# A change to a kernel

A Trainium2 kernel in raw Bass. Each change is traced through the code before it is run; then its result is given, and at the end why.

## The inputs

From the reference program:

~~~python
kernel_name = 'mk_decoder_preln_d1_seqx_r4_a85ea0'
~~~

The reference program's inputs, by name, type and shape:

~~~text
x: float32 [16, 128, 256]
ctx_1024: float32 [16, 128, 256]
L0_attn_Wq: float32 [256, 1024]
L0_attn_Wk: float32 [256, 1024]
L0_attn_Wv: float32 [256, 1024]
L0_attn_Wr: float32 [1024, 256]
L0_xattn_w_q: float32 [256, 1024]
L0_xattn_w_k: float32 [256, 1024]
L0_xattn_w_v: float32 [256, 1024]
L0_xattn_w_o: float32 [1024, 256]
L0_ffn_w_in: float32 [1024, 256]
L0_ffn_w_out: float32 [256, 512]
L0_ffn_w1: float32 [1024, 256]
L0_ffn_w2: float32 [8, 256, 512]
L0_ffn_wg: float32 [2, 256]
L0_ffn_we: float32 [8, 256]
L0_ffn_gb: float32 [2]
L0_ffn_eb: float32 [8]
~~~

## The kernel

This version passes the check below. Parts that the changes do not touch are left out, as marked.

~~~python
from contextlib import ExitStack
import concourse.bass as bass
from concourse import mybir
F32 = mybir.dt.float32
F32R = mybir.dt.float32r
ACT = mybir.ActivationFunctionType
ALU = mybir.AluOpType
AX = mybir.AxisListType
P = 128
B, S, D = 16, 128, 256
HEADS, HD = 16, 64
INNER = HEADS * HD
# ... lines 13 to 15 left out
NG = GROUPS + NE
# ... lines 17 to 19 left out
SCALE = HD ** -0.5
LARGE = 3e38
TPG = 4
GT = TPG * P
NGRP = B // TPG
KT = D // P
PAIRS = HEADS // 2
HT = HID // P
CHUNK = KT * INNER
# ... lines 29 to 36 left out
BUFS = 3
HSLOTS = 12
def build(nc, x, ctxT, wq, wk, wv, wr, xq, xk, xv, xr, w1, win, wout, w2, wgate, bgate, out):
    ctx = ExitStack()
    with ctx:
        def sem(name):
            return ctx.enter_context(nc.semaphore(name))
        def sb(name, shape, dt=F32, stack=ctx):
            return stack.enter_context(nc.sbuf_tensor(name, shape, dt))
        def ps(name):
            return ctx.enter_context(nc.psum_tensor(name, [P, 2, 512], F32))
        xres = sb("xres", [P, B, D])
        stage = sb("stage", [P, STAGES, CHUNK])
        ident = sb("ident", [P, P])
        mask = sb("mask", [P, P])
        z = sb("z", [P, TPG, D])
        zhi = sb("zhi", [P, KT, GT], F32R)
        zlo = sb("zlo", [P, KT, GT], F32R)
        bnst = sb("bnst", [P, TPG, 6])
        mv = sb("mv", [P, TPG, 2])
        veps = sb("veps", [P, TPG])
        rstd = sb("rstd", [P, TPG])
        mhalf = sb("mhalf", [P, TPG])
        eps = sb("eps", [P, TPG])
        psS, psW, psT, psA = ps("psS"), ps("psW"), ps("psT"), ps("psA")
        x_first = [sem(f"x_first{t}") for t in range(TPG)]
        x_in = [sem(f"x_in{g}") for g in range(1, NGRP)]
        stage_in = [sem(f"stage_in{k}") for k in range(STAGES)]
        gate_in, ctx_in = sem("gate_in"), sem("ctx_in")
        zeroed, consts, ffn_ones, ffn_consts = sem("zeroed"), sem("consts"), sem("ffn_ones"), sem("ffn_consts")
        w_hi, w_lo, w_lo_pool = sem("w_hi"), sem("w_lo"), sem("w_lo_pool")
        g_hi, g_lo = sem("g_hi"), sem("g_lo")
        c_hi, c_lo = sem("c_hi"), sem("c_lo")
        bn_done, bn_seen, mv_done, eps_done, rstd_done, z_done = (
# ... lines 71 to 77 stand in the diff
            sem("s_mm"), sem("min_done"), sem("exp_done"), sem("recip_done"), sem("prob_done"))
        pT_mm, pT_hi, pT_lo = sem("pT_mm"), sem("pT_hi"), sem("pT_lo")
        oT_mm, oT_hi, oT_lo = sem("oT_mm"), sem("oT_hi"), sem("oT_lo")
        proj_mm, res_done = sem("proj_mm"), sem("res_done")
        gate_mm, gate_biased, gate_T, gate_copied, gate_step, gate_exp = (
            sem("gate_mm"), sem("gate_biased"), sem("gate_T"), sem("gate_copied"), sem("gate_step"), sem("gate_exp"))
        ab_mm, silu_done, h_done, h_hi, h_lo = (
            sem("ab_mm"), sem("silu_done"), sem("h_done"), sem("h_hi"), sem("h_lo"))
        shared_mm, shared_added = sem("shared_mm"), sem("shared_added")
        slots_zero, sel_done, slot_mm, slot_step, slots_known, experts_known, weights_known = (
            sem("slots_zero"), sem("sel_done"), sem("slot_mm"), sem("slot_step"), sem("slots_known"),
            sem("experts_known"), sem("weights_known"))
        scattered = sem("scattered")
        w2_copied, w2_hi, w2_lo, unsel_done = sem("w2_copied"), sem("w2_hi"), sem("w2_lo"), sem("unsel_done")
        w2_in = [sem(f"w2_in{k}") for k in range(HT)]
        hl_in = [sem(f"hl_in{i}") for i in range(LOADS)]
        hT_mm, hT_hi, hT_lo, y_mm, y_copied = sem("hT_mm"), sem("hT_hi"), sem("hT_lo"), sem("y_mm"), sem("y_copied")
        y_out = [sem(f"y_out{i}") for i in range(BUFS)]
        yg_in = [sem(f"yg_in{i}") for i in range(YGS)]
        added, stored = sem("added"), sem("stored")
# ... lines 98 to 106 left out
        def product(o, lhs, rhs, start, stop, **kw):
            (lh, ll), (rh, rl) = lhs, rhs
# ... lines 109 to 120 left out
        def ln_rows(dve, g, row_g):
            dve.wait_ge(rstd_done, g + 1)
            if not (isinstance(g, int) and g == 0):
                dve.wait_ge(zT_mm, g * KT)
            for t in range(TPG):
                nc.vector.tensor_scalar(z[:, t, :], row_tile(row_g, t), mv[:, t, 0:1], rstd[:, t:t + 1],
                                        ALU.subtract, ALU.mult).then_inc(z_done, 1)
# ... lines 128 to 132 left out
        def ln_rows_pool(pool, g, row_g, tiles):
            if 0 in tiles:
                pool.wait_ge(rstd_done, g + 1)
                pool.wait_ge(zT_mm, g * KT)
                pool.sem_inc(rstd_seen, 1)
            for t in tiles:
                nc.gpsimd.tensor_tensor(z[:, t, :], row_tile(row_g, t), mv[:, t, 0:1].broadcast_to([P, D]),
                                        ALU.subtract).then_inc(z_centred, 1)
# ... lines 141 to 144 left out
        def z_transposes(pe, g, banks):
            pe.wait_ge(z_done, (g + 1) * TPG)
            for k in range(KT):
                for t in range(TPG):
                    mm = nc.tensor.transpose(banks[:, k, t * P:(t + 1) * P], z[:, t, k * P:(k + 1) * P], ident[:])
                mm.then_inc(zT_mm, 1)
        def z_split_hi(act, g, banks, hi=None):
            hi = zhi if hi is None else hi
            for k in range(KT):
                act.wait_ge(zT_mm, g * KT + k + 1)
                nc.scalar.activation(hi[:, k, :], banks[:, k, :], ACT.Copy).then_inc(z_hi, 1)
        def z_split_lo(dve, g, banks, split=None):
            hi, lo = split or (zhi, zlo)
            for k in range(KT):
                dve.wait_ge(z_hi, g * KT + k + 1)
                nc.vector.tensor_tensor(lo[:, k, :], banks[:, k, :], hi[:, k, :].bitcast(F32),
                                        ALU.subtract).then_inc(z_lo, 1)
# ... lines 162 to 168 left out
        def gate_logits(pe, g, z_g):
            pe.wait_ge(z_lo, (g + L0 + 1) * KT)
            for k in range(KT):
                mm = product(psW[0:NG, 0, :], (gws[0][:, k, :], gws[1][:, k, :]), (z_g[0][:, k, :], z_g[1][:, k, :]),
                             k == 0, k == KT - 1)
            mm.then_inc(gate_mm, 1)
        def token_half(pair, z_g, t, half, k):
            r, c = slice(t * P, (t + 1) * P), slice(half * HID, (half + 1) * HID)
            return product(pair[:, half, :], (z_g[0][:, k, r], z_g[1][:, k, r]), (w1s[0][:, k, c], w1s[1][:, k, c]),
                           k == 0, k == KT - 1)
        w1s = [sb(f"w1_{n}", [P, KT, 2 * HID], F32R) for n in ("hi", "lo")]
        graw = sb("graw", [P, KT, NG])
        gbias = sb("gbias", [NG, 1])
        gws = [sb(f"gw_{n}", [P, KT, NG], F32R) for n in ("hi", "lo")]
# ... lines 183 to 187 left out
        PIECES += ["win", "wout"]
# ... lines 189 to 199 left out
        def load(sp, n, src):
            if n >= STAGES:
                wait_lo(sp, PIECES[n - STAGES])
            sp.dma_start(piece(n, src.shape), src).then_inc(stage_in[n % STAGES], 16)
        def weights_hi(act, n, dst, scale=1.0):
            act.wait_ge(stage_in[n % STAGES], 16 * (n // STAGES + 1))
            nc.scalar.activation(dst, piece(n, dst.shape), ACT.Copy, scale=scale).then_inc(w_hi, 1)
        def weights_lo(dve, n, dst, hi, scale=1.0):
            dve.wait_ge(w_hi, n + 1)
            nc.vector.scalar_tensor_tensor(dst, piece(n, dst.shape), scale, hi.bitcast(F32),
                                           ALU.mult, ALU.subtract).then_inc(w_lo, 1)
        def weights_lo_pool(pool, n, dst, hi):
            pool.wait_ge(w_hi, n + 1)
            nc.gpsimd.tensor_tensor(dst, piece(n, dst.shape), hi.bitcast(F32), ALU.subtract).then_inc(w_lo_pool, 1)
        def k_rows(w):
            return w.rearrange("(k p) n -> p k n", p=P)
        def chunk(c):
            return stage[:, c // 4, (c % 4) * HID:(c % 4 + 1) * HID]
        H_AT = (6, 7, 8, 9, 10, 11, 0, 1, 2, 3, 4, 5)
        wq_hi = sb("wq_hi", [P, KT, INNER], F32R)
        wq_lo = sb("wq_lo", [P, KT, INNER], F32R)
        att = ExitStack()
        with att:
            def ab(name, shape, dt=F32):
                return sb(name, shape, dt, att)
            wh = [wq_hi] + [ab(f"w{n}_hi", [P, KT, INNER], F32R) for n in "kv"]
            wl = [wq_lo] + [ab(f"w{n}_lo", [P, KT, INNER], F32R) for n in "kv"]
            zero = ab("zero", [P, HID])
            wo_hi = ab("wo_hi", [P, PAIRS, D], F32R)
            wo_lo = ab("wo_lo", [P, PAIRS, D], F32R)
# ... lines 230 to 237 stand in the diff
            psums = ab("psums", [P, TPG * 2])
            rsum = ab("rsum", [P, TPG * 2])
            pT = [ab(f"pT_{n}", [P, 2, GT], F32R) for n in ("hi", "lo")]
            oT = [ab(f"oT_{n}", [P, 2, TPG, P], F32R) for n in ("hi", "lo")]
            Q, K, V = 0, 1, 2
            HC, HP = INNER // 2, PAIRS // 2
            lower, upper = slice(0, HC), slice(HC, INNER)
            def columns(w, src, c, scale):
                return (k_rows(src)[:, :, c], wh[w][:, :, c], wl[w][:, :, c], scale)
            def pair_rows(src, r):
                return (k_rows(src)[:, r, :], wo_hi[:, r, :], wo_lo[:, r, :], 1.0)
            pieces = [columns(Q, wq, lower, -SCALE), columns(K, wk, lower, 1.0), columns(V, wv, lower, 1.0),
                       columns(V, wv, upper, 1.0), columns(Q, wq, upper, -SCALE), pair_rows(wr, slice(0, HP)),
                       columns(K, wk, upper, 1.0), pair_rows(wr, slice(HP, PAIRS))]
            N_SELF = len(pieces)
            pieces += [columns(Q, xq, lower, -SCALE), columns(K, xk, lower, 1.0),
                       columns(V, xv, lower, 1.0), columns(V, xv, upper, 1.0), pair_rows(xr, slice(0, HP)),
                       columns(Q, xq, upper, -SCALE), columns(K, xk, upper, 1.0), pair_rows(xr, slice(HP, PAIRS))]
            N_ATT = len(pieces)
            pieces += [(k_rows(w1)[:, :, c], w1s[0][:, :, c], w1s[1][:, :, c], 1.0) for c in (lower, upper)]
            pieces += [(k_rows(win), wq_hi[:], wq_lo[:], 1.0)]
            late_sources = [k_rows(wout)]
            SWAPS = {(0, 0): ("wq upper", "wr lower"), (0, 1): ("wk upper",), (0, 2): ("wr upper",),
                     (NGRP - 1, 3): ("xq lower",), (NGRP - 1, 4): ("xk lower",), (NGRP - 1, 5): ("xv lower",),
                     (NGRP - 1, 7): ("xv upper",), (NGRP, 0): ("xr lower", "xq upper"), (NGRP, 1): ("xk upper",),
                     (NGRP, 2): ("xr upper",), (2 * NGRP - 1, 3): ("w1 lower",), (2 * NGRP - 1, 5): ("w1 upper",)}
            assert len(pieces) == PIECES.index("wout")
            STEPS = 2 * NGRP * PAIRS
            PEEL = 3
            LN_AT = PEEL
            GATE_AT = (2 * NGRP - 1, 4)
            N_CONST = 4
            head_rows = [slice(h * HD, (h + 1) * HD) for h in range(2)]
            def banks(pair):
                return flat(pair[:]).rearrange("p (b h q) -> p b h q", b=TPG, h=2)
            def swaps(G, j):
                return [(PIECES.index(n), n in BY_POOL) for n in SWAPS.get((G, j), ())] if isinstance(G, int) else []
            block = att.enter_context(nc.Block())
            @block.sync
            def _(sp):
                xv_ = x.rearrange("(g t p) d -> g p t d", p=P, t=TPG)
                for t in range(TPG):
                    sp.dma_start(xres[:, t, :], xv_[0][:, t, :]).then_inc(x_first[t], 16)
                for n in range(STAGES):
                    load(sp, n, pieces[n][0])
                ctx_v = ctxT.rearrange("(k p) t -> p k t", p=P)
                sp.dma_start(graw[:], k_rows(wgate)).then_inc(gate_in, 16)
                sp.dma_start(gbias[:], bgate).then_inc(gate_in, 16)
                for n in range(STAGES, 2 * STAGES):
                    load(sp, n, pieces[n][0])
                for g in range(1, NGRP):
                    sp.dma_start(xres[:, g * TPG:(g + 1) * TPG, :], xv_[g]).then_inc(x_in[g - 1], 16)
                for n in range(2 * STAGES, N_SELF):
                    load(sp, n, pieces[n][0])
# ... lines 292 to 295 left out
                sp.dma_start(craw, ctx_v[:, :, 0:GT]).then_inc(ctx_in, 16)
                for n in range(N_SELF, N_ATT):
                    load(sp, n, pieces[n][0])
                for g in range(1, NGRP):
                    sp.wait_ge(c_lo, g)
                    sp.dma_start(craw, ctx_v[:, :, g * GT:(g + 1) * GT]).then_inc(ctx_in, 16)
                sp.wait_ge(c_lo, NGRP)
                for n in range(N_ATT, len(pieces)):
                    load(sp, n, pieces[n][0])
                load(sp, len(pieces), late_sources[0])
                sp.wait_ge(slots_zero, 16)
            @block.gpsimd
            def _(pool):
# ... lines 309 to 319 left out
                def step(G, j, after):
# ... lines 321 to 327 left out
                    if j == PAIRS - 2 and after == 1:
                        pool.wait_ge(c_hi, G + 2 - NGRP)
                        nc.gpsimd.tensor_tensor(flat(clo[:]), flat(craw), flat(chi[:]).bitcast(F32),
                                                ALU.subtract).then_inc(c_lo, 1)
                    if j == LN_AT:
                        ln_scale(pool, G + 1)
                    if j in (LN_AT + 1, LN_AT + 2):
                        t = (j - LN_AT - 1) * 2
                        ln_rows_pool(pool, G + 1, G + 1 - after * NGRP, range(t, t + 2))
                    for n, by_pool in swaps(G, j):
                        _, hi, lo, _ = pieces[n]
                        if by_pool:
                            weights_lo_pool(pool, n, lo, hi)
# ... lines 341 to 345 left out
                        step(G, j, 0)
                    for j in range(PEEL):
                        step(G + 1, j, 0)
                for j in range(PEEL, PAIRS):
                    step(NGRP - 1, j, 1)
                for j in range(PEEL):
                    step(NGRP, j, 1)
                with pool.Fori(NGRP, 2 * NGRP - 1) as G:
                    for j in range(PEEL, PAIRS):
                        step(G, j, 1)
                    for j in range(PEEL):
                        step(G + 1, j, 1)
                for j in range(PEEL, PAIRS):
                    step(2 * NGRP - 1, j, 2)
            @block.scalar
            def _(act):
                act.preload_act_table(ACT.Exp)
# ... lines 363 to 374 stand in the diff
                def pT_split(s):
                    for i in range(2):
                        act.wait_ge(pT_mm, 2 * s + i - 1)
                        nc.scalar.activation(pT[0][:, i, :], psT[:, i, :], ACT.Copy).then_inc(pT_hi, 1)
                def oT_split(s, parity):
                    act.wait_ge(oT_mm, 2 * s)
                    for h, r in enumerate(head_rows):
                        nc.scalar.activation(oT[0][r, parity, :, :], banks(psT)[r, :, h, :], ACT.Copy).then_inc(oT_hi, 1)
                def step(G, j, after, first=False):
                    s = G * PAIRS + j
                    if not first:
                        pT_split(s)
                    for i in range(2):
                        act.wait_ge(min_done, 2 * s + i + 1)
                        if not first:
                            act.wait_ge(pT_mm, 2 * s + i - 1)
                        for n in range(i * TPG, (i + 1) * TPG):
                            e = nc.scalar.activation(prob[:, n, :], flat(psS[:])[:, n * P:(n + 1) * P], ACT.Exp,
# ... lines 393 to 401 stand in the diff
                        v_split(G, 1, j, 0)
                    if j == PAIRS - 2:
                        z_split_hi(act, G + 1, psW)
                    if j == PAIRS - 1 and after < 2:
                        for t in range(TPG):
                            v_split(G + 1, 0, t, t % 2)
                    for n, _ in swaps(G, j):
                        if n == N_ATT - 1:
                            act.wait_ge(proj_mm, NGRP * PAIRS)
                        _, hi, _, scale = pieces[n]
                        weights_hi(act, n, hi, scale)
                    if isinstance(G, int) and (G, j) == GATE_AT:
                        act.wait_ge(gate_in, 32)
                        nc.scalar.activation(gws[0][:], graw[:], ACT.Copy).then_inc(g_hi, 1)
                def first_hi(n):
                    weights_hi(act, n, pieces[n][1], pieces[n][3])
                first_hi(Q)
# ... lines 419 to 425 stand in the diff
                        first_hi(3)
                step(0, 0, 0, first=True)
                for j in range(1, PEEL):
                    step(0, j, 0)
                with act.Fori(0, NGRP - 1) as G:
                    for j in range(PEEL, PAIRS):
                        step(G, j, 0)
                    for j in range(PEEL):
                        step(G + 1, j, 0)
                for j in range(PEEL, PAIRS):
                    step(NGRP - 1, j, 1)
                for j in range(PEEL):
                    step(NGRP, j, 1)
                with act.Fori(NGRP, 2 * NGRP - 1) as G:
                    for j in range(PEEL, PAIRS):
                        step(G, j, 1)
                    for j in range(PEEL):
                        step(G + 1, j, 1)
                for j in range(PEEL, PAIRS):
                    step(2 * NGRP - 1, j, 2)
                act.preload_act_table(ACT.Silu)
                pT_split(STEPS)
                act.wait_ge(qk_mm, 2 * STEPS)
                weights_hi(act, N_ATT + 2, wq_hi[:])
# ... lines 450 to 461 stand in the diff
                    nc.vector.tensor_tensor(v[1][:, t, c], psW[:, bank, :], v[0][:, t, c].bitcast(F32),
                                            ALU.subtract).then_inc(v_lo, 1)
                def pT_split(s):
                    for i in range(2):
                        dve.wait_ge(pT_hi, 2 * s + i - 1)
                        nc.vector.tensor_tensor(pT[1][:, i, :], psT[:, i, :], pT[0][:, i, :].bitcast(F32),
                                                ALU.subtract).then_inc(pT_lo, 1)
                def oT_split(s, parity):
                    for h, r in enumerate(head_rows):
                        dve.wait_ge(oT_hi, 2 * s - 1 + h)
                        nc.vector.tensor_tensor(oT[1][r, parity, :, :], banks(psT)[r, :, h, :],
                                                oT[0][r, parity, :, :].bitcast(F32), ALU.subtract).then_inc(oT_lo, 1)
                def step(G, j, after, causal=True, first=False, sub=0):
                    s = G * PAIRS + j
                    row_g = G + 1 - after * NGRP
                    for i in range(2):
                        dve.wait_ge(s_mm, 2 * s + i + 1)
                        r = slice(i * TPG, (i + 1) * TPG)
                        if causal:
                            dve.sem_inc(s_seen, 1)
                            for n in range(TPG):
                                sc = psS[:, i, n * P:(n + 1) * P]
                                m = nc.vector.tensor_tensor_reduce(sc, sc, mask[:], 1.0, LARGE, ALU.add, ALU.min,
                                                                   nmin[:, i * TPG + n:i * TPG + n + 1])
                        else:
                            m = nc.vector.tensor_reduce(nmin[:, r], psS[:, i, :].rearrange("p (n k) -> p n k", k=P),
                                                        AX.X, ALU.min)
                        m.then_inc(min_done, 1)
                    if not first:
                        pT_split(s)
                    if j == LN_AT:
                        if after:
                            dve.wait_ge(res_done, (G + 2 - NGRP if isinstance(G, int) else NGRP) + 1)
                        ln_stats(dve, G + 1, row_g)
                    for i in range(2):
                        dve.wait_ge(exp_done, 2 * s + i + 1)
# ... lines 498 to 504 stand in the diff
                        residual(dve, G - 1, sub)
                    if j < TPG:
                        v_split(G, 1, j, 0)
                    if j == PAIRS - 2:
                        z_split_lo(dve, G + 1, psW)
                    if j == PAIRS - 1 and after < 2:
                        for t in range(TPG):
                            v_split(G + 1, 0, t, t % 2)
                    for n, by_pool in swaps(G, j):
                        _, hi, lo, scale = pieces[n]
                        if not by_pool:
                            weights_lo(dve, n, lo, hi, scale)
                    if isinstance(G, int) and (G, j) == GATE_AT:
                        dve.wait_ge(g_hi, 1)
                        nc.vector.tensor_tensor(gws[1][:], graw[:], gws[0][:].bitcast(F32),
                                                ALU.subtract).then_inc(g_lo, 1)
                def first_lo(n):
                    weights_lo(dve, n, pieces[n][2], pieces[n][1], pieces[n][3])
                dve.sem_inc(res_done, 1)
                ln_stats(dve, 0, 0, x_first)
                ln_rows(dve, 0, 0)
                first_lo(Q)
# ... lines 527 to 533 stand in the diff
                        first_lo(3)
                step(0, 0, 0, first=True)
                for j in range(1, PEEL):
                    step(0, j, 0)
                for g in range(1, NGRP):
                    dve.wait_ge(x_in[g - 1], 16)
                with dve.Fori(0, NGRP - 1) as G:
                    for j in range(PEEL, PAIRS):
                        step(G, j, 0)
                    for j in range(PEEL):
                        step(G + 1, j, 0)
                for j in range(PEEL, PAIRS):
                    step(NGRP - 1, j, 1)
                for j in range(PEEL):
                    step(NGRP, j, 1, causal=False)
                with dve.Fori(NGRP, 2 * NGRP - 1) as G:
                    for j in range(PEEL, PAIRS):
                        step(G, j, 1, causal=False)
                    for j in range(PEEL):
                        step(G + 1, j, 1, causal=False, sub=1)
                for j in range(PEEL, PAIRS):
                    step(2 * NGRP - 1, j, 2, causal=False)
                pT_split(STEPS)
                weights_lo(dve, N_ATT + 2, wq_lo[:], wq_hi[:])
                oT_split(STEPS, 1)
            @block.tensor
            def _(pe):
                pe.wait_ge(consts, N_CONST)
                for _ in range(WARM):
                    nc.tensor.matmul(psA[:, 0, 0:P], ident[:], ident[:], start=True, stop=True)
                def qk_project(sub, G, j):
                    jj = j % PAIRS
                    sources = [(zhi, zlo), (chi, clo) if sub == 1 else (zhi, zlo)]
                    if jj == 0:
                        g = G + j // PAIRS
                    half = "lower" if jj < HP else "upper"
                    if jj % HP == 0:
                        wait_lo(pe, f"{'wx'[sub]}q {half}")
                    if j == 1:
                        pe.wait_ge(v_lo, G * 2 * TPG + TPG)
                    elif 2 <= j <= TPG + 1:
                        pe.wait_ge(v_lo, G * 2 * TPG + TPG + j - 1)
                    for n, (hi, lo) in enumerate(sources):
                        if n == K and jj % HP == 0:
                            wait_lo(pe, f"{'wx'[sub]}k {half}")
                            if sub == 1 and jj == 0:
                                pe.wait_ge(c_lo, g + 1 - NGRP)
                        for k in range(KT):
                            if n == Q and jj == 0:
                                pe.wait_ge(z_lo, g * KT + k + 1)
                            c = slice(jj * P, (jj + 1) * P)
                            mm = product(psW[:, n, :], (wh[n][:, k, c], wl[n][:, k, c]), (hi[:, k, :], lo[:, k, :]),
                                         k == 0, k == KT - 1)
                        mm.then_inc(qk_mm, 1)
                def v_project(sub, half, t, bank):
                    hi, lo = (chi, clo) if sub == 1 else (zhi, zlo)
                    c = slice(half * HC, (half + 1) * HC)
                    r = slice(t * P, (t + 1) * P)
                    for k in range(KT):
                        mm = product(psW[:, bank, :], (hi[:, k, r], lo[:, k, r]), (wh[V][:, k, c], wl[V][:, k, c]),
                                     k == 0, k == KT - 1)
                    mm.then_inc(v_mm, 1)
                def v_first_half(sub, G):
# ... lines 597 to 620 stand in the diff
                        if not first and i == 0:
                            pe.wait_ge(oT_lo, 2 * s - 2)
                        for n in range(TPG):
                            mm = nc.tensor.transpose(psT[:, i, n * P:(n + 1) * P], prob[:, i * TPG + n, :], ident[:])
                        mm.then_inc(pT_mm, 1)
                def weighted_values(s, j):
                    c = slice(j * P, (j + 1) * P)
                    pe.wait_ge(pT_lo, 2 * s)
                    for i in range(2):
                        for b in (2 * i, 2 * i + 1):
                            r = slice((b % 2) * D, (b % 2 + 1) * D)
                            keys = slice(b * P, (b + 1) * P)
                            mm = product(psT[:, i, r], tuple(t[:, b, c] for t in v), tuple(t[:, :, keys] for t in pT),
                                         True, True, skip_group_check=True)
                        mm.then_inc(oT_mm, 1)
                def out_project(j, parity):
                    for t in range(TPG):
                        mm = product(psA[:, t // 2, (t % 2) * D:(t % 2 + 1) * D], tuple(o[:, parity, t, :] for o in oT),
                                     (wo_hi[:, j, :], wo_lo[:, j, :]), j == 0 and t % 2 == 0, j == PAIRS - 1,
                                     skip_group_check=True)
                    mm.then_inc(proj_mm, 1)
                def step(sub, G, j, after, depth=2):
# ... lines 643 to 648 left out
                    elif after < 2:
                        qk_project(after, G, j + 1)
                    else:
                        pe.wait_ge(gate_in, 32)
                        pe.wait_ge(g_lo, 1)
                        gate_logits(pe, 0, (zhi, zlo))
                    if depth > 0:
                        if j == 1:
                            pe.wait_ge(v_lo, G * 2 * TPG + TPG)
                        if j == HP + 1:
                            pe.wait_ge(v_lo, G * 2 * TPG + 2 * TPG)
                        weighted_values(s, (j - 1) % PAIRS)
                    if depth > 1:
                        if j == 2:
                            pe.wait_ge(res_done, G + 1)
                            wait_lo(pe, f"{'wx'[sub]}r lower")
                        if j == HP + 2:
# ... lines 666 to 678 stand in the diff
                z_transposes(pe, 0, psW)
                qk_project(0, 0, 0)
                v_first_half(0, 0)
                step(0, 0, 0, 0, depth=0)
                for j in range(1, PEEL):
                    step(0, 0, j, 0, depth=min(j, 2))
                with pe.Fori(0, NGRP - 1) as G:
                    for j in range(PEEL, PAIRS):
                        step(0, G, j, 0)
                    for j in range(PEEL):
                        step(0, G + 1, j, 0)
                for j in range(PEEL, PAIRS):
                    step(0, NGRP - 1, j, 1)
                for j in range(PEEL):
                    step(1, NGRP, j, 1)
                with pe.Fori(NGRP, 2 * NGRP - 1) as G:
                    for j in range(PEEL, PAIRS):
# ... lines 696 to 701 left out
                out_project(PAIRS - 2, 0)
                wait_lo(pe, "w1 lower")
                wait_lo(pe, "w1 upper")
                pe.wait_ge(exp_done, 2 * STEPS)
                for k in range(KT):
                    token_half(psS, (zhi, zlo), 0, 0, k)
                weighted_values(STEPS, PAIRS - 1)
                for k in range(KT):
                    mm = token_half(psS, (zhi, zlo), 0, 1, k)
                mm.then_inc(ab_mm, 1)
                pe.wait_ge(oT_lo, 2 * STEPS)
                out_project(PAIRS - 1, 1)
        ffn = ExitStack()
        with ffn:
            def fb(name, shape, dt=F32):
                return sb(name, shape, dt, ffn)
            def hi_lo(name, shape):
                return fb(f"{name}_hi", shape, F32R), fb(f"{name}_lo", shape, F32R)
            wouts = hi_lo("wout", [P, HT, D])
            w2s = hi_lo("w2", [P, HT, NE * D])
            wins = (wq_hi, wq_lo)
            zs = [(zhi, zlo), hi_lo("z1", [P, KT, GT]), hi_lo("z2", [P, KT, GT]), (zhi, zlo)]
            hids = hi_lo("hid", [P, HT, GT])
            silu = fb("silu", [P, 2, GT])
            logitsT = fb("logitsT", [NG, GT])
            logits = fb("logits", [P, B, NG])
            probs = fb("probs", [P, B, NG])
            gmax = fb("gmax", [P, B])
            emax = fb("emax", [P, B, GROUPS])
            gsum = fb("gsum", [P, B])
            esum = fb("esum", [P, B, GROUPS])
            chosen = fb("chosen", [P, B, GROUPS])
            picked = fb("picked", [P, B, GROUPS])
            coef = fb("coef", [P, B, GROUPS])
            above = fb("above", [P, HID])
            ties = fb("ties", [P, HID])
            rank = fb("rank", [P, B, NE])
            wse = fb("wse", [P, B, NE])
            sel = fb("sel", [P, B, NE], F32R)
            unsel = fb("unsel", [P, B, NE])
            earlier = fb("earlier", [P, NE, NE])
# ... lines 743 to 767 left out
            slots_ps = psW[:, 0, 0:(B + 1) * NE].rearrange("p (t e) -> p t e", e=NE)
            ABS = [psS, psT]
            T_BANKS = [psS[:, 0, :], psS[:, 1, :], psW[:, 0, :]]
            Y_BANKS = [psT[:, 0, 0:D], psT[:, 1, 0:D], psW[:, 1, 0:D]]
# ... lines 772 to 783 left out
            W2_PARTS = [(k, slice(c * INNER, (c + 1) * INNER)) for k in range(HT) for c in range(2)]
# ... lines 785 to 849 left out
            def _(act):
# ... lines 851 to 858 left out
                def split(name):
# ... lines 860 to 863 left out
                    nc.scalar.activation(hids[0][:, m, :], silu[:, u % 2, :], ACT.Copy).then_inc(h_hi, 1)
                def w2_hi_part(i):
                    k, c = W2_PARTS[i]
                    act.wait_ge(w2_in[k], 16)
                    nc.scalar.activation(w2s[0][:, k, c], w2s[1][:, k, c].bitcast(F32), ACT.Copy).then_inc(w2_hi, 1)
                def bias(g):
# ... lines 870 to 872 left out
                    nc.scalar.activation(logitsT[:], psW[0:NG, 0, :], ACT.Identity, bias=gbias[:, 0:1]).then_inc(gate_biased, 1)
# ... lines 874 to 883 left out
                z_split_hi(act, 1 + L0, psW, zs[1][0])
# ... lines 885 to 890 left out
                z_split_hi(act, 2 + L0, psW, zs[2][0])
# ... lines 892 to 896 left out
                z_split_hi(act, 3 + L0, psW, zs[3][0])
# ... lines 898 to 921 left out
                def expert_hi(i):
# ... lines 923 to 925 left out
                    nc.scalar.activation(flat(hT(0, i)), T_BANKS[i % BUFS], ACT.Copy).then_inc(hT_hi, 1)
                def copy_rows(i):
# ... lines 928 to 930 left out
                    nc.scalar.activation(y_rows(i), Y_BANKS[i % BUFS], ACT.Copy).then_inc(y_copied, 1)
# ... lines 932 to 944 left out
            def _(dve):
# ... lines 946 to 959 left out
                def gate_maxima(r):
# ... lines 961 to 965 left out
                    link(nc.vector.tensor_tensor(lg, lg, wide(gmax[:, tiles], GROUPS), ALU.subtract))
                    link(nc.vector.tensor_tensor(le, le, wide(emax[:, tiles], PER_GROUP), ALU.subtract))
# ... lines 968 to 1015 left out
                def logits_copy(g):
                    dve.wait_ge(gate_T, g + 1)
                    nc.vector.tensor_copy(flat(logits[:, g * TPG:(g + 1) * TPG, :]),
                                          psW[:, 1, 0:TPG * NG]).then_inc(gate_copied, 1)
                def unit(u):
                    name = UNITS[u]
                    dve.wait_ge(silu_done, u + 1)
                    if name[0] == "H":
                        T = int(name[1:])
# ... lines 1025 to 1032 left out
                def split(name):
                    u, m = UNITS.index(name), int(name[2])
                    dve.wait_ge(h_hi, S_UNITS.index(name) + 1)
                    nc.vector.tensor_tensor(hids[1][:, m, :], silu[:, u % 2, :], hids[0][:, m, :].bitcast(F32),
                                            ALU.subtract).then_inc(h_lo, 1)
                def w2_lo_part(i):
                    k, c = W2_PARTS[i]
                    dve.wait_ge(w2_hi, i + 1)
                    nc.vector.tensor_tensor(w2s[1][:, k, c], w2s[1][:, k, c].bitcast(F32), w2s[0][:, k, c].bitcast(F32),
                                            ALU.subtract).then_inc(w2_lo, 1)
                def slots():
# ... lines 1044 to 1062 left out
                    link(nc.vector.tensor_tensor(high, pos, unsel[:], ALU.subtract))
# ... lines 1064 to 1078 left out
                def slot_weights():
                    link, linked = chain(slot_step, 13)
                    for c, match in enumerate((match1, match2)):
# ... lines 1082 to 1086 left out
                    for c, match in enumerate((match1, match2)):
# ... lines 1088 to 1096 left out
                z_split_lo(dve, 1 + L0, psW, zs[1])
                unit(3)
                ln_rows(dve, 2 + L0, 2)
                weights_lo(dve, N0, late[0][2], late[0][1])
# ... lines 1101 to 1104 left out
                z_split_lo(dve, 2 + L0, psW, zs[2])
# ... lines 1106 to 1113 left out
                z_split_lo(dve, 3 + L0, psW, zs[3])
# ... lines 1115 to 1152 left out
                for i in range(NT):
                    dve.wait_ge(hT_hi, i + 1)
                    nc.vector.tensor_tensor(flat(hT(1, i)), T_BANKS[i % BUFS], flat(hT(0, i)).bitcast(F32),
                                            ALU.subtract).then_inc(hT_lo, 1)
# ... lines 1157 to 1178 left out
            def _(pe):
                def unit(name):
# ... lines 1181 to 1188 left out
                    if name[0] == "H":
                        T = int(name[1:])
                        for half in range(2):
                            for k in range(KT):
                                mm = token_half(pair, zs[T // TPG], T % TPG, half, k)
                    else:
                        g, m = int(name[1]), int(name[2])
                        if m == 0:
                            wait_lo(pe, "win")
                        for half in range(2):
                            c = slice(half * HID + m * P, half * HID + (m + 1) * P)
                            for k in range(KT):
                                mm = product(pair[:, half, :], (wins[0][:, k, c], wins[1][:, k, c]),
                                             (zs[g][0][:, k, :], zs[g][1][:, k, :]), k == 0, k == KT - 1)
                    mm.then_inc(ab_mm, 1)
                def gate_transposes(g):
                    pe.wait_ge(gate_biased, g + 1)
                    for t in range(TPG):
                        tr = nc.tensor.transpose(psW[:, 1, t * NG:(t + 1) * NG], logitsT[:, t * P:(t + 1) * P],
                                                 ident[0:NG, 0:NG])
                    tr.then_inc(gate_T, 1)
                def z_turn(g):
                    pe.wait_ge(gate_copied, g)
                    z_transposes(pe, g + L0, psW)
                def shared_out(g):
# ... lines 1214 to 1219 left out
                    for t in range(TPG):
                        r = slice(t * P, (t + 1) * P)
                        for k in range(HT):
                            mm = product(psA[:, t // 2, (t % 2) * D:(t % 2 + 1) * D], (hids[0][:, k, r], hids[1][:, k, r]),
                                         (wouts[0][:, k, :], wouts[1][:, k, :]), k == 0 and t % 2 == 0, k == HT - 1,
                                         skip_group_check=True)
                    mm.then_inc(shared_mm, 1)
                def slot_counts():
                    pe.wait_ge(sel_done, 2)
                    pe.wait_ge(gate_copied, NGRP)
                    nc.tensor.matmul(slots_ps[:, 0:B, :], before[:], sel[:], start=True, stop=False, skip_group_check=True)
                    for t in range(B):
                        mm = nc.tensor.matmul(slots_ps[:, t + 1:B + 1, :], ones[:],
                                              sel[:, t, :].unsqueeze(1).broadcast_to([P, B - t, NE]), start=False,
                                              stop=t == B - 1, skip_group_check=True)
                    mm.then_inc(slot_mm, 1)
# ... lines 1236 to 1272 left out
                def expert(i):
# ... lines 1274 to 1277 left out
                    for k in range(HT):
                        mm = product(Y_BANKS[i % BUFS], (hT(0, i)[:, k, :], hT(1, i)[:, k, :]),
                                     tuple(w[:, k, bass.ds(offset, D)] for w in w2s), k == 0, k == HT - 1)
                    mm.then_inc(y_mm, 1)
# ... lines 1282 to 1296 left out
def kernel(**inputs):
# ... lines 1298 to 1307 left out
    arrays = {
# ... lines 1309 to 1312 left out
        "w1": c(a["L0_ffn_w1"].T), "win": c(a["L0_ffn_w_in"].T), "wout": c(a["L0_ffn_w_out"].T),
# ... lines 1314 to 1323 left out
~~~

## The check

Each version is built for the chip and then run in the instruction-level simulator with its race detector on. The run must end, and the outputs must be finite and agree with the reference within bounds. A version can fail by a data race, a semaphore race, a deadlock, NaN or inf, wrong values, a read of memory that it has not written, or a refusal by the build. The simulator fills memory that was never written with NaN and refuses most reads of bytes that still belong to an earlier tile.

## Change 1, to the kernel above

~~~diff
--- before.py
+++ after.py
@@ -71,7 +71,7 @@
             sem("bn_done"), sem("bn_seen"), sem("mv_done"), sem("eps_done"), sem("rstd_done"), sem("z_done"))
         rstd_seen, z_centred = sem("rstd_seen"), sem("z_centred")
         zT_mm, z_hi, z_lo = sem("zT_mm"), sem("z_hi"), sem("z_lo")
-        qk_mm, q_hi, q_lo, k_hi, k_lo = sem("qk_mm"), sem("q_hi"), sem("q_lo"), sem("k_hi"), sem("k_lo")
+        qk_mm, q_copied, k_copied = sem("qk_mm"), sem("q_copied"), sem("k_copied")
         v_mm, v_hi, v_lo = sem("v_mm"), sem("v_hi"), sem("v_lo")
         s_seen = sem("s_seen")
         s_mm, min_done, exp_done, recip_done, prob_done = (
@@ -230,8 +230,8 @@
             craw = stage[:, 2, CHUNK // 2:].rearrange("p (k t) -> p k t", k=KT)
             chi = ab("chi", [P, KT, GT], F32R)
             clo = ab("clo", [P, KT, GT], F32R)
-            q = [ab(f"q_{n}", [P, GT], F32R) for n in ("hi", "lo")]
-            kt = [ab(f"kt_{n}", [P, GT], F32R) for n in ("hi", "lo")]
+            q = ab("q", [P, GT])
+            kt = ab("kt", [P, GT])
             v = [ab(f"v_{n}", [P, TPG, INNER], F32R) for n in ("hi", "lo")]
             nmin = ab("nmin", [P, TPG * 2])
             prob = ab("prob", [P, TPG * 2, P])
@@ -363,12 +363,9 @@
                 def split_context(cg):
                     act.wait_ge(ctx_in, (cg + 1) * 16)
                     nc.scalar.activation(flat(chi[:]), flat(craw), ACT.Copy).then_inc(c_hi, 1)
-                def qk_split(G, j):
-                    n = G * PAIRS + j
-                    act.wait_ge(qk_mm, 2 * n + 1)
-                    nc.scalar.activation(q[0][:], psW[:, Q, :], ACT.Copy).then_inc(q_hi, 1)
-                    act.wait_ge(qk_mm, 2 * n + 2)
-                    nc.scalar.activation(kt[0][:], psW[:, K, :], ACT.Copy).then_inc(k_hi, 1)
+                def q_copy(G, j):
+                    act.wait_ge(qk_mm, 2 * (G * PAIRS + j) + 1)
+                    nc.scalar.activation(q[:], psW[:, Q, :], ACT.Copy).then_inc(q_copied, 1)
                 def v_split(G, half, t, bank):
                     act.wait_ge(v_mm, G * 2 * TPG + half * TPG + t + 1)
                     nc.scalar.activation(v[0][:, t, half * HC:(half + 1) * HC], psW[:, bank, :], ACT.Copy).then_inc(v_hi, 1)
@@ -393,9 +390,10 @@
                                                      bias=nmin[:, n:n + 1], scale=-1.0, accum_out=psums[:, n:n + 1])
                         e.then_inc(exp_done, 1)
                         if i == 0 and (j + 1 < PAIRS or after < 2):
-                            qk_split(G, j + 1)
-                            if j == PAIRS - 2 and after == 1:
-                                split_context(G + 1 - NGRP)
+                            q_copy(G, j + 1)
+                    if j == PAIRS - 2 and after == 1:
+                        act.wait_ge(qk_mm, 2 * (s + 2))
+                        split_context(G + 1 - NGRP)
                     if not first:
                         oT_split(s, (j + 1) % 2)
                     if j < TPG:
@@ -419,7 +417,7 @@
                 z_split_hi(act, 0, psW)
                 first_hi(K)
                 first_hi(V)
-                qk_split(0, 0)
+                q_copy(0, 0)
                 for t in range(TPG):
                     v_split(0, 0, t, t % 2)
                     if t == 0:
@@ -450,12 +448,9 @@
                 oT_split(STEPS, 1)
             @block.vector
             def _(dve):
-                def qk_split(G, j):
-                    n = G * PAIRS + j
-                    dve.wait_ge(q_hi, n + 1)
-                    nc.vector.tensor_tensor(q[1][:], psW[:, Q, :], q[0][:].bitcast(F32), ALU.subtract).then_inc(q_lo, 1)
-                    dve.wait_ge(k_hi, n + 1)
-                    nc.vector.tensor_tensor(kt[1][:], psW[:, K, :], kt[0][:].bitcast(F32), ALU.subtract).then_inc(k_lo, 1)
+                def k_copy(G, j):
+                    dve.wait_ge(qk_mm, 2 * (G * PAIRS + j) + 2)
+                    nc.vector.tensor_copy(kt[:], psW[:, K, :]).then_inc(k_copied, 1)
                 def v_split(G, half, t, bank):
                     dve.wait_ge(v_hi, G * 2 * TPG + half * TPG + t + 1)
                     c = slice(half * HC, (half + 1) * HC)
@@ -498,7 +493,7 @@
                         r = slice(i * TPG, (i + 1) * TPG)
                         nc.vector.reciprocal(rsum[:, r], psums[:, r]).then_inc(recip_done, 1)
                         if i == 0 and (j + 1 < PAIRS or after < 2):
-                            qk_split(G, j + 1)
+                            k_copy(G, j + 1)
                     if not first:
                         oT_split(s, (j + 1) % 2)
                     if j == 1 and not (isinstance(G, int) and G == 0):
@@ -527,7 +522,7 @@
                 z_split_lo(dve, 0, psW)
                 first_lo(K)
                 first_lo(V)
-                qk_split(0, 0)
+                k_copy(0, 0)
                 for t in range(TPG):
                     v_split(0, 0, t, t % 2)
                     if t == 0:
@@ -597,24 +592,22 @@
                     wait_lo(pe, f"{'wx'[sub]}v lower")
                     for t in range(TPG):
                         if t < 2:
-                            pe.wait_ge((q_lo, k_lo)[t], G * PAIRS + 1)
+                            pe.wait_ge((q_copied, k_copied)[t], G * PAIRS + 1)
                         else:
                             pe.wait_ge(v_lo, G * 2 * TPG + t - 1)
                         v_project(sub, 0, t, t % 2)
                 def scores(s, first=False):
-                    pe.wait_ge(q_lo, s + 1)
-                    pe.wait_ge(k_lo, s + 1)
+                    pe.wait_ge(q_copied, s + 1)
+                    pe.wait_ge(k_copied, s + 1)
                     if not first:
                         pe.wait_ge(exp_done, 2 * s)
-                    (q_hi_, q_lo_), (k_hi_, k_lo_) = q, kt
                     for b in range(TPG):
                         c = slice(b * P, (b + 1) * P)
-                        for n, (lhs, rhs) in enumerate(((q_hi_, k_lo_), (q_hi_, k_hi_), (q_lo_, k_hi_))):
-                            for h, r in enumerate(head_rows):
-                                mm = nc.tensor.matmul(psS[:, h, c], lhs[r, c], rhs[r, c], start=n == 0, stop=n == 2,
-                                                      skip_group_check=True)
-                                if b == TPG - 1 and n == 2:
-                                    mm.then_inc(s_mm, 1)
+                        for h, r in enumerate(head_rows):
+                            mm = nc.tensor.matmul(psS[:, h, c], q[r, c], kt[r, c], start=True, stop=True,
+                                                  skip_group_check=True)
+                            if b == TPG - 1:
+                                mm.then_inc(s_mm, 1)
                 def p_transposes(s, first=False):
                     for i in range(2):
                         pe.wait_ge(prob_done, 2 * s + i - 1)
@@ -666,13 +659,13 @@
                             wait_lo(pe, f"{'wx'[sub]}r upper")
                         out_project((j - 2) % PAIRS, j % 2)
                     if j < TPG:
-                        pe.wait_ge(q_lo, s + 2)
+                        pe.wait_ge(q_copied, s + 2)
                         if j == 0:
                             wait_lo(pe, f"{'wx'[sub]}v upper")
                         v_project(sub, 1, j, 0)
                     if j == PAIRS - 2:
-                        pe.wait_ge(q_lo, s + 2)
-                        pe.wait_ge(k_lo, s + 2)
+                        pe.wait_ge(q_copied, s + 2)
+                        pe.wait_ge(k_copied, s + 2)
                         z_transposes(pe, G + 1, psW)
                     if j == PAIRS - 1 and after < 2:
                         v_first_half(after, G + 1)
~~~

### Trace

1. The hunks in order.
   - Semaphores: `q_hi, q_lo, k_hi, k_lo` become `q_copied, k_copied`.
   - Buffers: `q` and `kt` go from F32R hi/lo pairs to one F32 `[P, GT]` tile each, which frees 4 KiB per partition.
   - ACT: `qk_split` becomes `q_copy`, which reads psW bank Q only. `split_context` moves behind the `i` loop with a new wait on `qk_mm`, and the prologue call is renamed.
   - DVE: `qk_split` becomes `k_copy`, which reads psW bank K; the step and prologue calls are renamed.
   - PE: `v_first_half` and `scores` take the new waits. Scores go from three F32R products to one F32 matmul per (b, h). Step waits are renamed at `j < TPG` and `j == PAIRS - 2`.

2. Counts. `q_copied` rises only on ACT and `k_copied` only on DVE, once per call. The prologue gives 1 to each. Step s gives s+2 if `j + 1 < PAIRS or after < 2`. Step 0 ends at 2, step 7 at 9, and step 62 (with NGRP = 4, the last group's j = 6) at 64. Step 63 has `after == 2` and adds nothing. `scores(63)` waits for 64. `v_first_half` for group G waits for 8G+1: 1 in the prologue, 9 after step 7. Each count is reached, and each semaphore has a single producer queue.

3. Could q be overwritten while `scores(s)` still reads it? ACT in step s waits `qk_mm >= 2*(s+1)+1`, raised by the last Q matmul of pair s+1. The opening lines of PE's `step`, with the place of the `scores` call, are left out. The diff does not alter that order; the old q hi write hung on the same count. With scores ahead of the projection, the Trainium skill's page on TensorE says matmuls start and complete in program order, so that increment follows the score reads. The count orders `q`.

4. `kt` now has DVE as its only writer, straight after `dve.wait_ge(qk_mm, 2*(G*PAIRS+j)+2)`. For pair 1 that is 4, the K projection's own increment. It covers both the data in bank K and the earlier score reads of `kt`. The removed `q_hi` and `k_hi` waits brought ACT's write of the hi halves, which no longer exist. Nothing else on DVE near it needs them: `v_split` waits `v_hi`, `oT_split` waits `oT_hi`, and the reciprocals wait `exp_done`.

5. psW bank 0. Formerly DVE also read Q, so PE waited `q_lo`; now only ACT reads it. At `j < TPG`, PE waits `q_copied >= s+2` and then writes bank 0 with `v_project(sub, 1, j, 0)`. Did `q_lo` also stand for DVE's older reads of bank 0? In step 0, `qk_project` is called with j = 1 and waits `v_lo >= 8G+4`, all first-half splits. In step 1, j = 2 waits 8G+5, the upper t = 0 split. In step 4, j = 5 waits 8G+8. Each comes before the Q write, so the v reads are covered without `q_lo`.

6. psW bank 1. K of pair s+1 overwrites K of pair s; `scores(s)` has waited `k_copied >= s+1`. In `v_first_half`, t = 0 goes to bank 0 after `q_copied`, and t = 1 to bank 1 after `k_copied`. Concurrent access is ACT on bank 0, DVE on bank 1. At `PAIRS - 2`, `z_transposes` fills both banks after both waits. After it, the Q write waits `z_lo` g*KT+1 (bank 0 split) and the K write follows g*KT+2. No bank is shared unordered.

7. Moved `split_context`. It writes `chi`, which PE reads for K in cross groups. At s with j = 6 the last such read is K of pair s+1, which raises `qk_mm` to 2(s+1)+2 = 2(s+2), exactly the new wait. V reads of `chi` ended at j = 3. Pool's `clo` write waits `c_hi`, so it inherits this. First trip G = NGRP-1: c_hi becomes 1 and Pool waits G+2-NGRP = 1.

8. Could the move deadlock? ACT first needs `min_done` 2s+2, which DVE raises before any k_copy, and `pT_mm` 2s for the previous pair. K of pair s+1 is on PE without needing `split_context` of this step. PE's `z_transposes` needs `k_copied` s+2; DVE needs only `exp_done` 2s+1 and `qk_mm` for it. PE first waits for `c_lo` in the next step. Pool's probability lines are left out, but ACT's exponentials for i = 1 now come earlier than `c_hi`. No cycle shows.

9. Did ACT's old K wait protect weight swaps? `xk lower` is converted at (NGRP-1, 4). Lower K was last read for jj = 3, issued in step 2; ACT has waited for Q of pair 5, later in PE order. `xk upper` at (NGRP, 1): jj = 7 was read in step 6 of the previous group, also earlier. `xr upper` has its own `proj_mm` wait, and `win` waits `qk_mm` 2*STEPS. `zhi` is rewritten only after `zT_mm`, raised behind all projections of that group.

10. The scores themselves. Operands `q[r, c]` and `kt[r, c]` are F32 in SBUF, 64 partitions starting at 0 or 64 on both sides, output 128 fp32 columns in bank h of psS. F32 operands already occur in the warm-up matmul and transposes. The two row tiles go to different banks, as the skill's PSUM page demands. `start=True` for each b clears bits but leaves earlier columns' data, and nothing accumulates. `b == TPG - 1` gives two `s_mm` increments per step, h = 0 first, so 2s+1 still means bank 0 is complete.

11. Values. The hi/lo triple approximated the fp32 product; a direct F32 product keeps q and k unrounded. The `-SCALE` factor remains in the Q weights. `ACT.Copy` and `tensor_copy` write fp32 from fp32 PSUM, legal on both engines. `scores(0)` reads q and kt after counts of 1, so no byte is read unwritten.

12. psS reuse: `exp_done >= 2*s` stays and implies DVE's in-place mask through `min_done`. Later attention buffers shift by the freed space; the FFN lines are partly left out and show no dependence on q or kt.

13. Nothing found leads to a failure. The riskiest new access is `v_project` writing bank 0 with only ACT's copy awaited; it is closed by `pe.wait_ge(q_copied, s + 2)` together with the `v_lo` waits in `qk_project`. The moved `chi` write is closed by `act.wait_ge(qk_mm, 2 * (s + 2))`. The forecast is a pass, with a small remainder for the unprinted step head.

Verdict before the run: it passes the check (chance of passing: 88 in 100).

### Result

The version passed the check. It also gave the right result on a Trainium2 chip.

## Why change 1 passed

A near version failed with a data race:

~~~text
RaceCondition: Single-core race (core 0)
WRITE(chi) without proper synchronization with prior op READ(chi) which is PE instruction #2262, but this WRITE is only synchronized with PE instructions through #2259.
Prior Instruction I-4629 :  PE Matmult out=[dt.float32@psW_set+512:[[1024, 128], [1, 512]]] in=[dt.float32r@chi_set:[[1024, 128], [1, 512]], dt.float32r@wk_lo_set+896:[[2048, 128], [1, 128]]] start_tensor_calc=False stop_tensor_calc=False tile_size=(128, 128) tile_position=(0, 0) 
[cut]
~~~

From that version to this one:

~~~diff
--- before.py
+++ after.py
@@ -218,5 +218,5 @@
         H_AT = (6, 7, 8, 9, 10, 11, 0, 1, 2, 3, 4, 5)
         wq_hi = sb("wq_hi", [P, KT, INNER], F32R)
-        wq_copied = sb("wq_copied", [P, KT, INNER], F32R)
+        wq_lo = sb("wq_lo", [P, KT, INNER], F32R)
         att = ExitStack()
         with att:
@@ -224,5 +224,5 @@
                 return sb(name, shape, dt, att)
             wh = [wq_hi] + [ab(f"w{n}_hi", [P, KT, INNER], F32R) for n in "kv"]
-            wl = [wq_copied] + [ab(f"w{n}_lo", [P, KT, INNER], F32R) for n in "kv"]
+            wl = [wq_lo] + [ab(f"w{n}_lo", [P, KT, INNER], F32R) for n in "kv"]
             zero = ab("zero", [P, HID])
             wo_hi = ab("wo_hi", [P, PAIRS, D], F32R)
@@ -256,5 +256,5 @@
             N_ATT = len(pieces)
             pieces += [(k_rows(w1)[:, :, c], w1s[0][:, :, c], w1s[1][:, :, c], 1.0) for c in (lower, upper)]
-            pieces += [(k_rows(win), wq_hi[:], wq_copied[:], 1.0)]
+            pieces += [(k_rows(win), wq_hi[:], wq_lo[:], 1.0)]
             late_sources = [k_rows(wout)]
             SWAPS = {(0, 0): ("wq upper", "wr lower"), (0, 1): ("wk upper",), (0, 2): ("wr upper",),
@@ -392,6 +392,7 @@
                         if i == 0 and (j + 1 < PAIRS or after < 2):
                             q_copy(G, j + 1)
-                            if j == PAIRS - 2 and after == 1:
-                                split_context(G + 1 - NGRP)
+                    if j == PAIRS - 2 and after == 1:
+                        act.wait_ge(qk_mm, 2 * (s + 2))
+                        split_context(G + 1 - NGRP)
                     if not first:
                         oT_split(s, (j + 1) % 2)
@@ -549,5 +550,5 @@
                     step(2 * NGRP - 1, j, 2, causal=False)
                 pT_split(STEPS)
-                weights_lo(dve, N_ATT + 2, wq_copied[:], wq_hi[:])
+                weights_lo(dve, N_ATT + 2, wq_lo[:], wq_hi[:])
                 oT_split(STEPS, 1)
             @block.tensor
@@ -712,5 +713,5 @@
             wouts = hi_lo("wout", [P, HT, D])
             w2s = hi_lo("w2", [P, HT, NE * D])
-            wins = (wq_hi, wq_copied)
+            wins = (wq_hi, wq_lo)
             zs = [(zhi, zlo), hi_lo("z1", [P, KT, GT]), hi_lo("z2", [P, KT, GT]), (zhi, zlo)]
             hids = hi_lo("hid", [P, HT, GT])
~~~

The riskiest place is `split_context`, in which ACT rewrites `chi`. In cross groups PE reads `chi` for K of pair s+1. The old `qk_split` waited `act.wait_ge(qk_mm, 2 * n + 2)` for its K copy, and `split_context`, queued behind it, was covered by that wait. `q_copy` waits only for `2 * (G * PAIRS + j) + 1`, called with j + 1: 2s+3, the Q product.

The new `act.wait_ge(qk_mm, 2 * (s + 2))` restores 2s+4, K's own increment, before the write.

The near version called `split_context` right after `q_copy` without it. Its message names WRITE(chi) against a PE Matmult into `psW_set+512` (bank K), reading `chi_set` and `wk_lo_set+896`. Since 896 = 7 × 128, this is pair 7, the one projected at j = `PAIRS - 2` = 6. The write was ordered only through #2259, while the read is #2262.

The deciding rule comes from code and message: a wait covers only work up to the counted increment. The skill's TensorE page adds that matmuls complete in program order, so K's increment also covers earlier V reads. The other differing lines only rename `wq_copied` to `wq_lo`.

The trace in hindsight. The forecast was right. Step 7 decided it: it took 2(s+1)+2 = 2(s+2) as the last `chi` read's increment, which the near version's message confirms.

Step 8 is false in "DVE needs only `exp_done` 2s+1 and `qk_mm`": `k_copy` also queues behind DVE's waits for `s_mm` 2s+2 and `pT_hi` 2s, both reachable. The conclusion of no cycle stands.

Steps 3 and 4 rested on the left-out head of PE's `step` for the place of `scores`, and step 8 on left-out Pool lines. The passing run settles those doubts for the checker; the chip run gave the right result. Step 13 ranked the bank 0 write first, but also named the `chi` write and its closing wait.

To carry over. When a change splits one engine's copies over two engines, list every later write on the first engine that relied on the removed wait, and check that its remaining count reaches the last read of the overwritten buffer.
